# Graph-layer kernel: block-diagonal weight matmul, bias spread through the tensor engine, and re-planned startup and remainder loads

A Trainium2 kernel in raw Bass, reviewed for correctness before it was run.

## The reference

~~~python
import numpy as np
import jax
import jax.numpy as jnp
def _softmax(x, axis=-1):
    return jax.nn.softmax(x, axis=axis)
def _gelu(x):
    return jax.nn.gelu(x, approximate=True)
def _silu(x):
    return jax.nn.silu(x)
def _sigmoid(x):
    return jax.nn.sigmoid(x)
def _layernorm(x, axis=-1, eps=1e-05):
    m = jnp.mean(x, axis=axis, keepdims=True)
    v = jnp.var(x, axis=axis, keepdims=True)
    return (x - m) / jnp.sqrt(v + eps)
def _scatter_add(tgt, idx, src, axis=0):
    return tgt.at[idx].add(src)
def _segment_sum(src, seg, n):
    return jax.ops.segment_sum(src, seg, n)
kernel_name = 'mk_adj_preln_d1_adj_r2_53883b'
def setup_inputs(seed: int=0):
    np.random.seed(seed)
    _w = jnp.asarray
    def _rec_inputs():
        import jax
        import jax.numpy as jnp
        _gk = jax.random.key(seed)
        x = 8.953e-05 + 1 * jax.random.normal(jax.random.fold_in(_gk, 1), (5000, 64), jnp.float32)
        _w = (1.0 + jnp.arange(5000, dtype=jnp.float32)) ** (-0.5)
        _w = _w / _w.mean()
        _pij = jnp.clip(0.0032 * _w[:, None] * _w[None, :], 0.0, 1.0)
        _a = jax.random.uniform(jax.random.fold_in(_gk, 2), (5000, 5000)) < _pij
        _a = jnp.logical_or(_a, jnp.eye(5000, dtype=bool))
        _af = _a.astype(jnp.float32)
        _af = _af * jax.random.uniform(jax.random.fold_in(_gk, 3), (5000, 5000), jnp.float32, 0.05, 1)
        adj = _af
        return (x, adj)
    x, adj = _rec_inputs()
    def _L0_gnn_setup():
        import jax, jax.numpy as jnp
        import numpy as np
        N = 5000
        F = 64
        H = 64
        EPS = 1e-07
        key = jax.random.key(seed)
        k1, k2, k3, k4, k5 = jax.random.split(key, 5)
        x = jax.random.normal(k1, (N, F), dtype=jnp.float32)
        adj_matrix = jax.random.uniform(k2, (N, N), dtype=jnp.float32)
        num_neighbors = jax.random.uniform(k3, (N,), dtype=jnp.float32)
        fc_w = jax.random.normal(k4, (H, 2 * F), dtype=jnp.float32) / np.sqrt(2 * F)
        fc_b = jax.random.normal(k5, (H,), dtype=jnp.float32) * 0.01
        return {'x': x, 'adj_matrix': adj_matrix, 'num_neighbors': num_neighbors, 'fc_w': fc_w, 'fc_b': fc_b}
    _L0_gnn_all = _L0_gnn_setup()
    _L0_gnn_in = {k: v for k, v in _L0_gnn_all.items() if k in ('num_neighbors', 'fc_w', 'fc_b')}
    del _L0_gnn_all
    return {'x': x, 'adj': adj, 'L0_gnn_num_neighbors': _L0_gnn_in['num_neighbors'], 'L0_gnn_fc_w': _L0_gnn_in['fc_w'], 'L0_gnn_fc_b': _L0_gnn_in['fc_b']}
def reference(x, adj, L0_gnn_num_neighbors, L0_gnn_fc_w, L0_gnn_fc_b):
    import jax
    import jax.numpy as jnp
    def _L0_gnn_ref(x, adj_matrix, num_neighbors, fc_w, fc_b):
        import jax, jax.numpy as jnp
        import numpy as np
        N = 5000
        F = 64
        H = 64
        EPS = 1e-07
        neighbors = adj_matrix @ x
        neighbors = neighbors / (num_neighbors[:, None] + EPS)
        self_and_neighbor = jnp.concatenate([x, neighbors], axis=-1)
        out = self_and_neighbor @ fc_w.T + fc_b
        return jax.nn.relu(out)
    h = jnp.maximum(_layernorm(x, axis=-1), 0.0)
    x = x + _L0_gnn_ref(h, adj, L0_gnn_num_neighbors, L0_gnn_fc_w, L0_gnn_fc_b)
    return x
_drawn_inputs = setup_inputs
def setup_inputs(seed=0):
    import zlib
    import numpy as np
    out = dict(_drawn_inputs(seed))
    spreads = {}
    factors = {}
    for name, (base, spread) in spreads.items():
        noise = np.random.default_rng([zlib.crc32(name.encode()), seed]).standard_normal(out[name].shape)
        drawn = base * np.exp(spread * noise) if base else spread * noise
        out[name] = jnp.asarray(drawn.astype(out[name].dtype))
    for name, factor in factors.items():
        out[name] = (out[name] * factor).astype(out[name].dtype)
    return out
~~~

## The kernel before

This version passed the check below.

~~~python
from contextlib import ExitStack
import numpy as np
import concourse.bass as bass
from concourse import mybir
ALU = mybir.AluOpType
ACT = mybir.ActivationFunctionType
F32 = mybir.dt.float32
AX_X = mybir.AxisListType.X
LANES = 128
BLOCK = 512
RUN = BLOCK // LANES
HALF = 64
RAW = 32768
LANDINGS = 24
REM_STEP = 4
REM_GAP = 8
LN_EPS = 1e-5
DIV_EPS = 1e-7
P = 512
GROUPS = [(0, 4, 0), (4, 5, 2), (9, 1, 5)]
ALIGN = 1
BANK_BLOCKS = (0, 2, 4, 6, 8, 9)
STEPS = [(4, 4, 4, 4, 4, 4, 4, 4, 4, 4), (4, 2, 4, 4, 2, 4, 4, 2, 2, 1), (4, 4, 4, 4, 4, 4, 4, 2, 2, 1)]
RING = [(16, 0), (12, 6), (83, 59)]
def gnn_layer(nc, x, adj_groups, num_neighbors, fc_t, fc_b, out):
    N, F = x.shape
    assert F == HALF
    CH = N // LANES
    REM = N - CH * LANES
    TILES = CH + 1
    FULL = CH // RUN
    TAIL_RUN = CH - FULL * RUN
    TAIL0 = FULL * BLOCK
    REM0 = CH * LANES
    ROWS = FULL * RUN
    SIDE = (N - TAIL0) // 2
    LAST_LANES = SIDE // 2
    PAD0 = LAST_LANES // 32 * 32
    assert 0 < REM <= 32 and TAIL_RUN == RUN - 1 and TILES % (2 * RUN) == 0 and FULL % 2 and 4 * LAST_LANES == N - TAIL0
    G = len(GROUPS)
    BT = 2 * RUN
    SETS = TILES // BT
    PAIRS = FULL // 2
    LAST = PAIRS + 1
    ALONE = [n - m for m, n in zip(BANK_BLOCKS, BANK_BLOCKS[1:])].index(1)
    WIDTH = [v.shape[1] for v in adj_groups]
    WIDEST = max(WIDTH) // BLOCK
    def banks(g):
        return range(GROUPS[g][2], GROUPS[g + 1][2] if g + 1 < G else LAST + 1)
    def sides(g, b):
        w = SIDE if b == LAST else BLOCK // 2 if b == ALONE else BLOCK
        c = (BANK_BLOCKS[b] - GROUPS[g][0]) * BLOCK
        return [(0, c, w), (1, c + w, w)]
    LOADS = []
    for g in range(G):
        for m in range(FULL + 1):
            n = RUN if m < FULL else TAIL_RUN
            LOADS += [(g, m, i, min(n, i + STEPS[g][m])) for i in range(0, n, STEPS[g][m])]
    FIRST_LOAD = [[ld[0] for ld in LOADS].index(g) for g in range(G)]
    def place(n):
        g, m, i0, _ = LOADS[n]
        return (RING[g][1] + m * RUN + i0) % RING[g][0] * WIDTH[g]
    def place_end(n):
        return place(n) + (LOADS[n][3] - LOADS[n][2]) * WIDTH[LOADS[n][0]]
    def loads_before(n):
        over = [k + 1 for k in range(n) if place(k) < place_end(n) and place(n) < place_end(k)]
        return max(over + [n - LANDINGS + 1, 0])
    assert max(place_end(n) for n in range(len(LOADS))) <= RAW
    TURN_AFTER = {(0, 3): 1, (0, 7): 2, (0, 13): 3, (0, 21): 4}
    WEIGH_AFTER = {(0, 5): 1, (0, 11): 2, (0, 19): 3, (0, 27): 4}
    SPREAD_AFTER = (0, 38)
    REM_AFTER = {(0, 33): 0, (1, 11): 1, (2, 3): 2}
    FLIP_AFTER = {(1, 7): 0, (1, 9): 1, (2, 9): 2, (2, 13): 3, (2, 17): 4}
    PRELOAD_AFTER = (2, 25)
    LN_OPS = 8
    with ExitStack() as ctx:
        def sb(name, shape, dt=F32):
            return ctx.enter_context(nc.sbuf_tensor(name, shape, dt))
        def sem(name):
            return ctx.enter_context(nc.semaphore(name))
        raw = sb("raw", [LANES, RAW])
        adj_rem = sb("adj_rem", [LANES, WIDEST, BLOCK + REM_GAP])
        x_sb = sb("x_sb", [LANES, TILES, F])
        out_sb = sb("out_sb", [LANES, TILES, F])
        g_sb = sb("g_sb", [LANES, TILES, F])
        cen = sb("cen", [LANES, BT * F])
        h_pairs = [sb(f"h_pairs{i}", [LANES, BT * F]) for i in range(2)]
        ht = [sb(f"ht{i}", [LANES, BLOCK]) for i in range(2)]
        ht_rows = sb("ht_rows", [LANES, 2 * SIDE])
        ht_rem = sb("ht_rem", [LANES, LANES])
        rnn_bc = sb("rnn_bc", [LANES, SETS, BLOCK])
        sums = [sb(f"sums{i}", [LANES, BLOCK]) for i in range(2)]
        nn = sb("nn", [LANES, TILES])
        rnn = sb("rnn", [LANES, TILES])
        rnn_diag = [sb(f"rnn_diag{i}", [LANES, 2, BLOCK]) for i in range(2)]
        own_half = sb("own_half", [LANES, LANES])
        w_both = sb("w_both", [2 * F, 2 * F])
        bias = sb("bias", [LANES, F])
        ident = sb("ident", [LANES, LANES])
        ident_twice = sb("ident_twice", [LANES, F])
        ones = sb("ones", [LANES, HALF])
        mean = sb("mean", [LANES, BT])
        var = sb("var", [LANES, BT])
        std = sb("std", [LANES, BT])
        rstd = sb("rstd", [LANES, BT])
        warm = sb("warm", [LANES, 1])
        acc = [ctx.enter_context(nc.psum_tensor(f"acc{b}", [LANES, BLOCK], F32)) for b in range(LAST)]
        turned = ctx.enter_context(nc.psum_tensor("turned", [LANES, BLOCK], F32))
        y = [ctx.enter_context(nc.psum_tensor(f"y{s}", [LANES, BLOCK], F32)) for s in range(2)]
        acc.append(turned)
        x_cleared = sem("x_cleared")
        x_loaded = [sem("x_loaded_main"), sem("x_loaded_last")]
        nn_cleared = sem("nn_cleared")
        nn_loaded = sem("nn_loaded")
        weights_loaded = sem("weights_loaded")
        bias_loaded = sem("bias_loaded")
        landed = [sem(f"landed{k}") for k in range(LANDINGS)]
        rem_loaded = sem("rem_loaded")
        ln_dve = sem("ln_dve")
        ln_act = sem("ln_act")
        ident_cleared = sem("ident_cleared")
        ident_ready = sem("ident_ready")
        warm_ready = sem("warm_ready")
        rem_cleared = sem("rem_cleared")
        rnn_chain = sem("rnn_chain")
        diag_ready = sem("diag_ready")
        ones_ready = sem("ones_ready")
        halves_ready = sem("halves_ready")
        turned_done = sem("turned_done")
        turned_copied = sem("turned_copied")
        weighed = sem("weighed")
        g_copied = sem("g_copied")
        self_copied = sem("self_copied")
        spread_done = sem("spread_done")
        spread_copied = sem("spread_copied")
        load_used = sem("load_used")
        rem_used = sem("rem_used")
        scaled = sem("scaled")
        flipped = sem("flipped")
        summed = sem("summed")
        out_ready = sem("out_ready")
        stored = sem("stored")
        last_stored = sem("last_stored")
        def flat(v):
            return v.rearrange("p t f -> p (t f)")
        def blocks(v, m0, m1):
            return v[:, 0:ROWS, :].rearrange("p (i m) f -> p i (m f)", m=FULL)[:, :, m0 * F:m1 * F]
        def nodes(v, m0, m1):
            return v[0:TAIL0, :].rearrange("(p i m) f -> p i (m f)", i=RUN, m=FULL)[:, :, m0 * F:m1 * F]
        def tail(v):
            return v[0:LAST_LANES, ROWS:TILES, :].rearrange("p (s i) f -> p s (i f)", s=2)
        def tail_nodes(v):
            return v[TAIL0:N, :].rearrange("(s p i) f -> p s (i f)", s=2, i=2)
        def tail_half(v, i):
            return v[0:LAST_LANES, ROWS:TILES, :].rearrange("p (s i) f -> p i s f", s=2)[:, i, :, :]
        def split(v):
            return v.rearrange("p (i k) -> p i k", i=RUN)
        def tile_major(v, r=RUN):
            return v.rearrange("k (p i) -> k i p", i=r)
        def bcast(v):
            return v.unsqueeze(2).to_broadcast([LANES, v.shape[1], F])
        def loaded(n):
            return landed[n % LANDINGS], 16 * (n // LANDINGS) + 16
        block = ctx.enter_context(nc.Block())
        @block.sync
        def _(sp):
            def load(n):
                g, m, i0, i1 = LOADS[n]
                w = WIDTH[g]
                if loads_before(n):
                    sp.wait_ge(load_used, loads_before(n))
                r = RUN if m < FULL else TAIL_RUN
                rows = adj_groups[g][m * BLOCK:m * BLOCK + r * LANES, 0:w].rearrange("(p i) c -> p (i c)", i=r)
                sp.dma_start(raw[:, place(n):place_end(n)], rows[:, i0 * w:i1 * w]).then_inc(loaded(n)[0], 16)
            for k in range(2):
                r = slice(ROWS // 2 * k, ROWS // 2 * (k + 1))
                sp.dma_start(x_sb[:, r, :], x[0:TAIL0, :].rearrange("(p r) f -> p r f", r=ROWS)[:, r, :]
                             ).then_inc(x_loaded[0], 16)
            sp.wait_ge(x_cleared, 1)
            sp.dma_start(tail(x_sb), tail_nodes(x)).then_inc(x_loaded[1], 16)
            for n in range(len(LOADS)):
                load(n)
            sp.wait_ge(out_ready, LAST + 1)
            sp.dma_start(tail_nodes(out), tail(out_sb)).then_inc(last_stored, 16)
            sp.wait_ge(last_stored, 16)
        @block.gpsimd
        def _(pool):
            nc.gpsimd.memset(ident[:], 0.0).then_inc(ident_cleared, 1)
            pool.wait_ge(ident_cleared, 1)
            nc.gpsimd.affine_select(out=ident[:], in_=ident[:], compare_op=ALU.not_equal, fill=1.0, base=0,
                                    pattern=[[-1, LANES]], channel_multiplier=1).then_inc(ident_ready, 1)
            nc.gpsimd.memset(adj_rem[:], 0.0).then_inc(rem_cleared, 1)
            nc.gpsimd.memset(ones[:], 1.0).then_inc(ones_ready, 1)
            nc.gpsimd.memset(ht_rem[:], 0.0).then_inc(rem_cleared, 1)
            nc.gpsimd.memset(own_half[:], 0.0).then_inc(ones_ready, 1)
            pool.wait_ge(ones_ready, 2)
            for s in range(2):
                k = slice(s * HALF, (s + 1) * HALF)
                nc.gpsimd.memset(own_half[k, k], 1.0).then_inc(ones_ready, 1)
        @block.scalar
        def _(act):
            def load_rem(g):
                w = WIDTH[g]
                if g:
                    act.wait_ge(rem_used, g)
                else:
                    act.wait_ge(rem_cleared, 2)
                lanes = slice(0, REM * REM_STEP, REM_STEP)
                k = w // BLOCK
                if k:
                    act.dma_start(adj_rem[lanes, 0:k, 0:BLOCK],
                                  adj_groups[g][REM0:N, 0:w].rearrange("r (k c) -> r k c", k=k)).then_inc(rem_loaded, 16)
                else:
                    act.dma_start(adj_rem[lanes, 0, 0:w], adj_groups[g][REM0:N, 0:w]).then_inc(rem_loaded, 16)
            def load_weights():
                for s in range(2):
                    act.dma_start(w_both[s * F:(s + 1) * F, :].rearrange("r (k c) -> r k c", k=2),
                                  fc_t.rearrange("(k r) c -> r k c", k=2)).then_inc(weights_loaded, 16)
                act.dma_start(bias[:], fc_b.rearrange("(a f) -> a f", a=1).to_broadcast([LANES, F])
                              ).then_inc(bias_loaded, 16)
            def load_counts():
                act.wait_ge(nn_cleared, 1)
                act.dma_start(nn[:, 0:ROWS], num_neighbors[0:TAIL0].rearrange("(p r) -> p r", r=ROWS)
                              ).then_inc(nn_loaded, 16)
                act.dma_start(nn[0:LAST_LANES, ROWS:TILES].rearrange("p (s i) -> p s i", s=2),
                              num_neighbors[TAIL0:N].rearrange("(s p i) -> p s i", s=2, i=2)).then_inc(nn_loaded, 16)
            def ln_square(b):
                act.wait_ge(ln_dve, LN_OPS * b + 3)
                nc.scalar.activation(sums[0][:], cen[:], ACT.Square).then_inc(ln_act, 1)
            def ln_std(b):
                act.wait_ge(ln_dve, LN_OPS * b + 5)
                nc.scalar.activation(std[:], var[:], ACT.Sqrt).then_inc(ln_act, 1)
            def copy_turned(b):
                act.wait_ge(turned_done, b + 1)
                if b >= 2:
                    act.wait_ge(weighed, b - 1)
                if b == SETS - 1:
                    for s in range(2):
                        k = turned[HALF:LANES, :].rearrange("k (s i p) -> k s p i", s=2, i=2)[:, s, 0:LAST_LANES, :]
                        nc.scalar.activation(ht_rows[HALF:LANES, s * SIDE:(s + 1) * SIDE].rearrange("k (p i) -> k p i", i=2),
                                             k, ACT.Copy)
                    nc.scalar.activation(
                        ht_rem[HALF:LANES, 0:REM * REM_STEP].rearrange("k (p i z) -> k p i z", i=2, z=REM_STEP)[:, :, :, 0],
                        k[:, LAST_LANES - REM // 2:LAST_LANES, :], ACT.Copy)
                nc.scalar.activation(ht[b % 2][:], turned[:], ACT.Copy).then_inc(turned_copied, 1)
            def copy_g(b):
                act.wait_ge(weighed, b + 1)
                for s in range(2):
                    t0 = BT * b + RUN * s
                    nc.scalar.activation(g_sb[:, t0:t0 + RUN, :], split(y[s][:])[:, :, F:2 * F], ACT.Copy
                                         ).then_inc(g_copied, 1)
            def copy_spread(b):
                act.wait_ge(spread_done, b + 1)
                w = BLOCK if b != ALONE else BLOCK // 2 + SIDE
                nc.scalar.activation(rnn_bc[:, b, 0:w], y[b % 2][:, 0:w], ACT.Copy).then_inc(spread_copied, 1)
            def store(g):
                m0, m1 = GROUPS[g][0], GROUPS[g + 1][0]
                act.wait_ge(out_ready, banks(g)[-1] + 1)
                act.dma_start(nodes(out, m0, m1), blocks(out_sb, m0, m1)).then_inc(stored, 16)
            act.wait_ge(warm_ready, 1)
            nc.scalar.activation(std[:, 0:1], warm[:], ACT.Sqrt)
            load_weights()
            for b in range(SETS):
                ln_square(b)
                ln_std(b)
                if b == 0:
                    copy_turned(0)
                else:
                    copy_g(b - 1)
                    copy_turned(b)
                if b == 1:
                    load_counts()
                    load_rem(0)
            copy_g(SETS - 1)
            for b in range(SETS):
                copy_spread(b)
            load_rem(1)
            store(0)
            load_rem(2)
            store(1)
            act.wait_ge(stored, 32)
        @block.vector
        def _(dve):
            nc.vector.memset(warm[:], 1.0).then_inc(warm_ready, 1)
            nc.vector.memset(x_sb[PAD0:LANES, ROWS:TILES, :], 0.0).then_inc(x_cleared, 1)
            nc.vector.memset(nn[:], 1.0).then_inc(nn_cleared, 1)
            def parts(b):
                if b < PAIRS:
                    rows = x_sb[:, 0:ROWS, :].rearrange("p (i m) f -> p i m f", m=FULL)[:, :, 2 * b:2 * b + 2, :]
                    return [(rows, lambda v: v.rearrange("p (i s) -> p i s", s=2),
                             lambda v: v.rearrange("p (i s f) -> p i s f", s=2, f=F))]
                both = [x_sb[:, FULL - 1:ROWS:FULL, :], x_sb[:, ROWS:TILES, :]]
                return [(both[s], lambda v, s=s: v.rearrange("p (i s) -> p s i", s=2)[:, s, :],
                         lambda v, s=s: v.rearrange("p (i s f) -> p s i f", s=2, f=F)[:, s, :, :]) for s in range(2)]
            def normalize(b):
                base = LN_OPS * b
                dve.wait_ge(x_loaded[0], 32)
                if b == SETS - 1:
                    dve.wait_ge(x_loaded[1], 16)
                for rows, narrow, wide in parts(b):
                    last = nc.vector.tensor_reduce(narrow(mean[:]), rows, AX_X, ALU.add)
                last.then_inc(ln_dve, 1)
                dve.wait_ge(ln_dve, base + 1)
                nc.vector.tensor_scalar(mean[:], mean[:], 1.0 / F, None, ALU.mult).then_inc(ln_dve, 1)
                dve.wait_ge(ln_dve, base + 2)
                for rows, narrow, wide in parts(b):
                    m = narrow(mean[:])
                    last = nc.vector.tensor_tensor(wide(cen[:]), rows, m.unsqueeze(len(m.shape)).to_broadcast(list(rows.shape)),
                                                   ALU.subtract)
                last.then_inc(ln_dve, 1)
                dve.wait_ge(ln_act, 2 * b + 1)
                nc.vector.tensor_reduce(var[:], sums[0][:].rearrange("p (t f) -> p t f", f=F), AX_X, ALU.add
                                        ).then_inc(ln_dve, 1)
                dve.wait_ge(ln_dve, base + 4)
                nc.vector.tensor_scalar(var[:], var[:], 1.0 / F, LN_EPS, ALU.mult, ALU.add).then_inc(ln_dve, 1)
                dve.wait_ge(ln_act, 2 * b + 2)
                nc.vector.reciprocal(rstd[:], std[:]).then_inc(ln_dve, 1)
                dve.wait_ge(ln_dve, base + 6)
                c = cen[:].rearrange("p (t f) -> p t f", f=F)
                nc.vector.tensor_tensor(c, c, bcast(rstd[:]), ALU.mult).then_inc(ln_dve, 1)
                dve.wait_ge(ln_dve, base + 7)
                if b >= 2:
                    dve.wait_ge(turned_done, b - 1)
                nc.vector.tensor_scalar(h_pairs[b % 2][:], cen[:], 0.0, None, ALU.max).then_inc(ln_dve, 1)
            def add_bias(b):
                if b == 0:
                    dve.wait_ge(bias_loaded, 16)
                for s in range(2):
                    m = 2 * b + s
                    to = blocks(out_sb, m, m + 1) if m < FULL else out_sb[:, ROWS:TILES, :]
                    dve.wait_ge(g_copied, 2 * b + s + 1)
                    nc.vector.tensor_tensor(to, split(y[s][:])[:, :, 0:F],
                                            bias[:].unsqueeze(1).to_broadcast([LANES, RUN, F]),
                                            ALU.add).then_inc(self_copied, 1)
            def invert_neighbors():
                dve.wait_ge(nn_loaded, 32)
                nc.vector.tensor_scalar(nn[:], nn[:], DIV_EPS, None, ALU.add).then_inc(rnn_chain, 1)
                dve.wait_ge(rnn_chain, 1)
                nc.vector.reciprocal(rnn[:], nn[:]).then_inc(rnn_chain, 1)
            def expand(b):
                dve.wait_ge(rnn_chain, 2)
                if b >= 2:
                    dve.wait_ge(spread_done, b - 1)
                m = BANK_BLOCKS[b]
                to = rnn_diag[b % 2]
                if b != ALONE:
                    shape = [LANES, RUN, LANES]
                    for s in range(2):
                        last = nc.vector.tensor_tensor(split(to[:, s, :]), ident[:].unsqueeze(1).to_broadcast(shape),
                                                       rnn[:, m + s:ROWS:FULL].unsqueeze(2).to_broadcast(shape), ALU.mult)
                else:
                    dve.wait_ge(halves_ready, 1)
                    shape = [LANES, RUN, F]
                    nc.vector.tensor_tensor(split(to[:, 0, 0:BLOCK // 2]), ident_twice[:].unsqueeze(1).to_broadcast(shape),
                                            rnn[:, m:ROWS:FULL].unsqueeze(2).to_broadcast(shape), ALU.mult)
                    shape = [LANES, RUN, LAST_LANES]
                    last = nc.vector.tensor_tensor(split(to[:, 1, 0:2 * SIDE]),
                                                   ident[:, 0:LAST_LANES].unsqueeze(1).to_broadcast(shape),
                                                   rnn[:, ROWS:TILES].unsqueeze(2).to_broadcast(shape), ALU.mult)
                last.then_inc(diag_ready, 1)
            def prepare_halves():
                dve.wait_ge(ident_ready, 1)
                nc.vector.tensor_tensor(ident_twice[:], ident[:, 0:F], ident[:, F:2 * F], ALU.add).then_inc(halves_ready, 1)
                dve.wait_ge(ln_dve, LN_OPS * SETS)
                nc.vector.memset(cen[:], 0.0).then_inc(halves_ready, 1)
            def wait_sums(g, b):
                dve.wait_ge(load_used, (FIRST_LOAD + [len(LOADS)])[g + 1])
                dve.wait_ge(spread_copied, SETS)
            def scale(g, b):
                wait_sums(g, b)
                if b >= 2:
                    dve.wait_ge(flipped, b - 1)
                nc.vector.tensor_tensor(split(sums[b % 2][:]), tile_major(acc[b][:]), split(rnn_bc[:, b, :]),
                                        ALU.mult).then_inc(scaled, 1)
            def scale_alone(g):
                wait_sums(g, ALONE)
                dve.wait_ge(halves_ready, 2)
                for s in range(2):
                    k = slice(s * HALF, (s + 1) * HALF)
                    last = nc.vector.tensor_tensor(split(cen[k, :])[:, :, s * HALF:(s + 1) * HALF],
                                                   tile_major(acc[ALONE][k, 0:BLOCK // 2]),
                                                   split(rnn_bc[k, ALONE, 0:BLOCK // 2]), ALU.mult)
                last.then_inc(scaled, 1)
            def scale_last(g):
                wait_sums(g, LAST)
                dve.wait_ge(flipped, LAST)
                for i in range(2):
                    nc.vector.tensor_tensor(sums[0][:, i * LAST_LANES:(i + 1) * LAST_LANES],
                                            tile_major(acc[LAST][:, 0:SIDE], 2)[:, i, :],
                                            rnn_bc[:, ALONE, BLOCK // 2 + i * LAST_LANES:BLOCK // 2 + (i + 1) * LAST_LANES],
                                            ALU.mult).then_inc(scaled, 1)
            def finish(b):
                m0, m1 = BANK_BLOCKS[b], BANK_BLOCKS[b + 1]
                o, to_add = blocks(out_sb, m0, m1), blocks(x_sb, m0, m1)
                dve.wait_ge(flipped, b + 1)
                nc.vector.tensor_tensor(o, split(y[b % 2][:, 0:RUN * F * (m1 - m0)]), o, ALU.add).then_inc(summed, 1)
                dve.wait_ge(summed, b + 1)
                nc.vector.scalar_tensor_tensor(o, o, 0.0, to_add, ALU.max, ALU.add).then_inc(out_ready, 1)
            def finish_last():
                for i in range(2):
                    dve.wait_ge(flipped, LAST + i + 1)
                    done = nc.vector.scalar_tensor_tensor(
                        tail_half(out_sb, i), y[i][0:LAST_LANES, 0:2 * F].rearrange("p (s f) -> p s f", s=2), 0.0,
                        tail_half(x_sb, i), ALU.max, ALU.add)
                done.then_inc(out_ready, 1)
            normalize(0)
            normalize(1)
            add_bias(0)
            normalize(2)
            add_bias(1)
            normalize(3)
            add_bias(2)
            normalize(4)
            invert_neighbors()
            add_bias(3)
            prepare_halves()
            add_bias(4)
            for b in range(SETS):
                expand(b)
            for g in range(G - 1):
                for b in banks(g):
                    if b == ALONE:
                        scale_alone(g)
                    else:
                        scale(g, b)
                for b in banks(g):
                    finish(b)
            scale_last(G - 1)
            finish_last()
        @block.tensor
        def _(pe):
            def turn(b):
                pe.wait_ge(ln_dve, LN_OPS * (b + 1))
                if b:
                    pe.wait_ge(turned_copied, b)
                for i in range(RUN):
                    c = slice(i * LANES, (i + 1) * LANES)
                    last = nc.tensor.transpose(turned[:, c], h_pairs[b % 2][:, c], ident[:])
                last.then_inc(turned_done, 1)
            def weigh(b):
                pe.wait_ge(turned_copied, b + 1)
                if b:
                    pe.wait_ge(self_copied, 2 * b)
                for i in range(RUN):
                    for s in range(2):
                        k = slice(s * F, (s + 1) * F)
                        c = i * LANES
                        apart = b == SETS - 1 and s == 1
                        last = nc.tensor.matmul(y[s][:, c:c + (F if apart else 2 * F)], ht[b % 2][k, c:c + LANES],
                                                w_both[k, 0:F if apart else 2 * F], start=True, stop=True)
                        if apart:
                            h = ht_rows[k, i:REM0 - TAIL0:TAIL_RUN] if i < TAIL_RUN else ht_rem[k, :]
                            last = nc.tensor.matmul(y[s][:, c + F:c + 2 * F], h, w_both[k, F:2 * F],
                                                    start=True, stop=True)
                last.then_inc(weighed, 1)
            def spread(b):
                if b < 2:
                    pe.wait_ge(self_copied, 2 * SETS)
                else:
                    pe.wait_ge(spread_copied, b - 1)
                pe.wait_ge(diag_ready, b + 1)
                if b == ALONE:
                    nc.tensor.matmul(y[b % 2][:, 0:BLOCK // 2], own_half[:], rnn_diag[b % 2][:, 0, 0:BLOCK // 2],
                                     start=True, stop=True)
                for s in range(2):
                    k = slice(s * HALF, (s + 1) * HALF)
                    c, r = slice(0, BLOCK), rnn_diag[b % 2][:, s, :]
                    if b == ALONE:
                        c = slice(BLOCK // 2, BLOCK // 2 + SIDE)
                        r = rnn_diag[b % 2][:, 1, s * SIDE:(s + 1) * SIDE]
                    last = nc.tensor.matmul(y[b % 2][k, c], ones[:, 0:HALF], r, start=True, stop=True,
                                            tile_position=(0, s * HALF))
                last.then_inc(spread_done, 1)
            def multiply(n, i):
                g, m, i0, i1 = LOADS[n]
                t = m * RUN + i
                c = place(n) + (i - i0) * WIDTH[g]
                for b in banks(g):
                    for s, c0, width in sides(g, b):
                        last = nc.tensor.matmul(acc[b][s * HALF:(s + 1) * HALF, 0:width], g_sb[:, t, :],
                                                raw[:, c + c0:c + c0 + width], start=t == 0, stop=t == CH - 1,
                                                tile_position=(0, s * HALF))
                if i == i1 - 1:
                    last.then_inc(load_used, 1)
            def remainder(g):
                pe.wait_ge(rem_loaded, 16 * (g + 1))
                for b in banks(g):
                    for s, c0, width in sides(g, b):
                        c = c0 % BLOCK
                        last = nc.tensor.matmul(acc[b][s * HALF:(s + 1) * HALF, 0:width], g_sb[:, CH, :],
                                                adj_rem[:, c0 // BLOCK, c:c + width], start=False, stop=False,
                                                tile_position=(0, s * HALF))
                last.then_inc(rem_used, 1)
            def flip(b):
                pe.wait_ge(scaled, b + 1)
                if b < 2:
                    pe.wait_ge(spread_copied, SETS)
                else:
                    pe.wait_ge(out_ready, b - 1)
                for i in range(RUN):
                    c = slice(i * LANES, (i + 1) * LANES)
                    if b != ALONE:
                        last = nc.tensor.transpose(y[b % 2][:, c], sums[b % 2][:, c], ident[:])
                    else:
                        last = nc.tensor.matmul(y[b % 2][:, i * F:(i + 1) * F], cen[:, c], ident_twice[:],
                                                start=True, stop=True)
                last.then_inc(flipped, 1)
            def preload_self():
                pe.wait_ge(out_ready, LAST)
                for i in range(2):
                    nc.tensor.matmul(y[i][0:LAST_LANES, 0:2 * F].rearrange("p (s f) -> p s f", s=2),
                                     ident[0:LAST_LANES, 0:LAST_LANES], tail_half(out_sb, i), start=True, stop=False)
            def flip_last():
                for i in range(2):
                    pe.wait_ge(scaled, LAST + i + 1)
                    nc.tensor.matmul(y[i][0:LAST_LANES, 0:2 * F], sums[0][:, i * LAST_LANES:(i + 1) * LAST_LANES],
                                     ident[:], start=False, stop=True).then_inc(flipped, 1)
            pe.wait_ge(ident_ready, 1)
            turn(0)
            pe.wait_ge(weights_loaded, 32)
            weigh(0)
            for n in range(len(LOADS)):
                g, m, i0, i1 = LOADS[n]
                pe.wait_ge(*loaded(n))
                for i in range(i0, i1):
                    at = (g, m * RUN + i)
                    if g == 0 and at[1] % BT == 0:
                        pe.wait_ge(g_copied, 2 * (at[1] // BT + 1))
                    multiply(n, i)
                    if at in TURN_AFTER:
                        turn(TURN_AFTER[at])
                    if at in WEIGH_AFTER:
                        weigh(WEIGH_AFTER[at])
                    if at == SPREAD_AFTER:
                        pe.wait_ge(ones_ready, 4)
                        for b in range(SETS):
                            spread(b)
                    if at in REM_AFTER:
                        remainder(REM_AFTER[at])
                    if at in FLIP_AFTER:
                        flip(FLIP_AFTER[at])
                    if at == PRELOAD_AFTER:
                        preload_self()
            flip_last()
def kernel(x, adj, L0_gnn_num_neighbors, L0_gnn_fc_w, L0_gnn_fc_b):
    import concourse.bacc as _bacc
    from concourse.bass_utils import run_bass_kernel_spmd as _run
    x = np.ascontiguousarray(x)
    n, f = x.shape
    whole = n // P * P
    order = np.concatenate([np.arange(whole).reshape(P, whole // P).T.ravel(), np.arange(whole, n)])
    adj_t = np.asarray(adj)[order][:, order].T
    arrays = {"x": x}
    for g, (first, tiles, _) in enumerate(GROUPS):
        part = adj_t[:, first * P:(first + tiles) * P]
        arrays[f"adj_group{g}"] = np.ascontiguousarray(np.pad(part, ((0, 0), (0, -part.shape[1] % ALIGN))))
    arrays["num_neighbors"] = np.ascontiguousarray(L0_gnn_num_neighbors)
    arrays["fc_t"] = np.ascontiguousarray(np.asarray(L0_gnn_fc_w).T)
    arrays["fc_b"] = np.ascontiguousarray(L0_gnn_fc_b)
    nc = _bacc.Bacc("TRN2", target_bir_lowering=False, num_devices=1)
    ap = {k: nc.dram_tensor(k, v.shape, mybir.dt.from_np(v.dtype), kind="ExternalInput").ap() for k, v in arrays.items()}
    out = nc.dram_tensor("out", (n, f), F32, kind="ExternalOutput").ap()
    gnn_layer(nc, ap["x"], [ap[f"adj_group{g}"] for g in range(len(GROUPS))], ap["num_neighbors"], ap["fc_t"],
              ap["fc_b"], out)
    r = _run(nc, [arrays], core_ids=[0])
    return r.results[0]["out"]
~~~

## The change

The change shortens the start of the kernel and makes its small transfers cheaper. Each pair of node tiles is now weighted by one full-depth matmul against a block-diagonal weight tile, instead of two half-depth ones. The bias arrives as a single row and is broadcast by a matmul with ones into a PSUM bank that is still idle. The tail of x is split so that most of it need not wait for the padding memset, and the eight remainder rows are placed sixteen lanes apart, with the narrow banks' columns loaded as two halves.

~~~diff
--- before.py
+++ after.py
@@ -11,9 +11,9 @@
 RUN = BLOCK // LANES
 HALF = 64
 RAW = 32768
 LANDINGS = 24
-REM_STEP = 4
+REM_STEP = 16
 REM_GAP = 8
 LN_EPS = 1e-5
 DIV_EPS = 1e-7
 P = 512
@@ -72,8 +72,9 @@
     REM_AFTER = {(0, 33): 0, (1, 11): 1, (2, 3): 2}
     FLIP_AFTER = {(1, 7): 0, (1, 9): 1, (2, 9): 2, (2, 13): 3, (2, 17): 4}
     PRELOAD_AFTER = (2, 25)
     LN_OPS = 8
+    REM_LOADS = [sum(1 + (w > BLOCK and w % (2 * BLOCK) > 0) for w in WIDTH[:g + 1]) for g in range(G)]
     with ExitStack() as ctx:
         def sb(name, shape, dt=F32):
             return ctx.enter_context(nc.sbuf_tensor(name, shape, dt))
         def sem(name):
@@ -93,13 +94,14 @@
         nn = sb("nn", [LANES, TILES])
         rnn = sb("rnn", [LANES, TILES])
         rnn_diag = [sb(f"rnn_diag{i}", [LANES, 2, BLOCK]) for i in range(2)]
         own_half = sb("own_half", [LANES, LANES])
-        w_both = sb("w_both", [2 * F, 2 * F])
+        w_both = sb("w_both", [2 * F, 2, 2 * F])
+        bias_row = sb("bias_row", [LANES, F])
+        ones = sb("ones", [LANES, LANES])
         bias = sb("bias", [LANES, F])
         ident = sb("ident", [LANES, LANES])
         ident_twice = sb("ident_twice", [LANES, F])
-        ones = sb("ones", [LANES, HALF])
         mean = sb("mean", [LANES, BT])
         var = sb("var", [LANES, BT])
         std = sb("std", [LANES, BT])
         rstd = sb("rstd", [LANES, BT])
@@ -111,10 +113,14 @@
         x_cleared = sem("x_cleared")
         x_loaded = [sem("x_loaded_main"), sem("x_loaded_last")]
         nn_cleared = sem("nn_cleared")
         nn_loaded = sem("nn_loaded")
+        weights_cleared = sem("weights_cleared")
         weights_loaded = sem("weights_loaded")
+        bias_cleared = sem("bias_cleared")
         bias_loaded = sem("bias_loaded")
+        bias_spread = sem("bias_spread")
+        bias_copied = sem("bias_copied")
         landed = [sem(f"landed{k}") for k in range(LANDINGS)]
         rem_loaded = sem("rem_loaded")
         ln_dve = sem("ln_dve")
         ln_act = sem("ln_act")
@@ -156,8 +162,14 @@
         def split(v):
             return v.rearrange("p (i k) -> p i k", i=RUN)
         def tile_major(v, r=RUN):
             return v.rearrange("k (p i) -> k i p", i=r)
+        def halves(v):
+            return v.rearrange("p (s c) -> p s c", s=2)
+        def weighed_tiles(i):
+            return y[i // 2][:, i % 2 * 4 * F:(i % 2 + 1) * 4 * F]
+        def weighed_parts(k, part):
+            return y[k][:].rearrange("p (i s q f) -> p i s q f", i=2, s=2, q=2)[:, :, :, part, :]
         def bcast(v):
             return v.unsqueeze(2).to_broadcast([LANES, v.shape[1], F])
         def loaded(n):
             return landed[n % LANDINGS], 16 * (n // LANDINGS) + 16
@@ -171,14 +183,20 @@
                     sp.wait_ge(load_used, loads_before(n))
                 r = RUN if m < FULL else TAIL_RUN
                 rows = adj_groups[g][m * BLOCK:m * BLOCK + r * LANES, 0:w].rearrange("(p i) c -> p (i c)", i=r)
                 sp.dma_start(raw[:, place(n):place_end(n)], rows[:, i0 * w:i1 * w]).then_inc(loaded(n)[0], 16)
-            for k in range(2):
+            def load_x(k):
                 r = slice(ROWS // 2 * k, ROWS // 2 * (k + 1))
                 sp.dma_start(x_sb[:, r, :], x[0:TAIL0, :].rearrange("(p r) f -> p r f", r=ROWS)[:, r, :]
                              ).then_inc(x_loaded[0], 16)
-            sp.wait_ge(x_cleared, 1)
-            sp.dma_start(tail(x_sb), tail_nodes(x)).then_inc(x_loaded[1], 16)
+            load_x(0)
+            load_x(1)
+            sp.dma_start(tail(x_sb)[0:PAD0], tail_nodes(x)[0:PAD0]).then_inc(x_loaded[1], 16)
+            sp.wait_ge(weights_cleared, 1)
+            for s in range(2):
+                k = slice(s * F, (s + 1) * F)
+                sp.dma_start(w_both[k, s, :].rearrange("r (k c) -> r k c", k=2), fc_t.rearrange("(k r) c -> r k c", k=2)
+                             ).then_inc(weights_loaded, 16)
             for n in range(len(LOADS)):
                 load(n)
             sp.wait_ge(out_ready, LAST + 1)
             sp.dma_start(tail_nodes(out), tail(out_sb)).then_inc(last_stored, 16)
@@ -188,13 +206,14 @@
             nc.gpsimd.memset(ident[:], 0.0).then_inc(ident_cleared, 1)
             pool.wait_ge(ident_cleared, 1)
             nc.gpsimd.affine_select(out=ident[:], in_=ident[:], compare_op=ALU.not_equal, fill=1.0, base=0,
                                     pattern=[[-1, LANES]], channel_multiplier=1).then_inc(ident_ready, 1)
+            nc.gpsimd.memset(bias_row[:], 0.0).then_inc(bias_cleared, 1)
+            nc.gpsimd.memset(ones[:], 1.0).then_inc(bias_cleared, 1)
             nc.gpsimd.memset(adj_rem[:], 0.0).then_inc(rem_cleared, 1)
-            nc.gpsimd.memset(ones[:], 1.0).then_inc(ones_ready, 1)
             nc.gpsimd.memset(ht_rem[:], 0.0).then_inc(rem_cleared, 1)
             nc.gpsimd.memset(own_half[:], 0.0).then_inc(ones_ready, 1)
-            pool.wait_ge(ones_ready, 2)
+            pool.wait_ge(ones_ready, 1)
             for s in range(2):
                 k = slice(s * HALF, (s + 1) * HALF)
                 nc.gpsimd.memset(own_half[k, k], 1.0).then_inc(ones_ready, 1)
         @block.scalar
@@ -204,21 +223,22 @@
                 if g:
                     act.wait_ge(rem_used, g)
                 else:
                     act.wait_ge(rem_cleared, 2)
+                rows = adj_groups[g][REM0:N, 0:w]
                 lanes = slice(0, REM * REM_STEP, REM_STEP)
-                k = w // BLOCK
+                k = w // (2 * BLOCK) * 2
                 if k:
                     act.dma_start(adj_rem[lanes, 0:k, 0:BLOCK],
-                                  adj_groups[g][REM0:N, 0:w].rearrange("r (k c) -> r k c", k=k)).then_inc(rem_loaded, 16)
-                else:
-                    act.dma_start(adj_rem[lanes, 0, 0:w], adj_groups[g][REM0:N, 0:w]).then_inc(rem_loaded, 16)
-            def load_weights():
-                for s in range(2):
-                    act.dma_start(w_both[s * F:(s + 1) * F, :].rearrange("r (k c) -> r k c", k=2),
-                                  fc_t.rearrange("(k r) c -> r k c", k=2)).then_inc(weights_loaded, 16)
-                act.dma_start(bias[:], fc_b.rearrange("(a f) -> a f", a=1).to_broadcast([LANES, F])
-                              ).then_inc(bias_loaded, 16)
+                                  rows[:, 0:k * BLOCK].rearrange("r (k c) -> r k c", k=k)).then_inc(rem_loaded, 16)
+                if w > k * BLOCK:
+                    act.dma_start(halves(adj_rem[lanes, k, :])[:, :, 0:(w - k * BLOCK) // 2],
+                                  rows[:, k * BLOCK:w].rearrange("r (s c) -> r s c", s=2)).then_inc(rem_loaded, 16)
+            def load_few():
+                act.wait_ge(bias_cleared, 1)
+                act.dma_start(bias_row[0:1, :], fc_b.rearrange("(a f) -> a f", a=1)).then_inc(bias_loaded, 16)
+                act.wait_ge(x_cleared, 1)
+                act.dma_start(tail(x_sb)[PAD0:LAST_LANES], tail_nodes(x)[PAD0:LAST_LANES]).then_inc(x_loaded[1], 16)
             def load_counts():
                 act.wait_ge(nn_cleared, 1)
                 act.dma_start(nn[:, 0:ROWS], num_neighbors[0:TAIL0].rearrange("(p r) -> p r", r=ROWS)
                               ).then_inc(nn_loaded, 16)
@@ -244,12 +264,11 @@
                         k[:, LAST_LANES - REM // 2:LAST_LANES, :], ACT.Copy)
                 nc.scalar.activation(ht[b % 2][:], turned[:], ACT.Copy).then_inc(turned_copied, 1)
             def copy_g(b):
                 act.wait_ge(weighed, b + 1)
-                for s in range(2):
-                    t0 = BT * b + RUN * s
-                    nc.scalar.activation(g_sb[:, t0:t0 + RUN, :], split(y[s][:])[:, :, F:2 * F], ACT.Copy
-                                         ).then_inc(g_copied, 1)
+                to = g_sb[:, BT * b:BT * (b + 1), :].rearrange("p (s i) f -> p i s f", s=2)
+                for k in range(2):
+                    nc.scalar.activation(to[:, 2 * k:2 * k + 2, :, :], weighed_parts(k, 1), ACT.Copy).then_inc(g_copied, 1)
             def copy_spread(b):
                 act.wait_ge(spread_done, b + 1)
                 w = BLOCK if b != ALONE else BLOCK // 2 + SIDE
                 nc.scalar.activation(rnn_bc[:, b, 0:w], y[b % 2][:, 0:w], ACT.Copy).then_inc(spread_copied, 1)
@@ -258,9 +277,9 @@
                 act.wait_ge(out_ready, banks(g)[-1] + 1)
                 act.dma_start(nodes(out, m0, m1), blocks(out_sb, m0, m1)).then_inc(stored, 16)
             act.wait_ge(warm_ready, 1)
             nc.scalar.activation(std[:, 0:1], warm[:], ACT.Sqrt)
-            load_weights()
+            load_few()
             for b in range(SETS):
                 ln_square(b)
                 ln_std(b)
                 if b == 0:
@@ -282,8 +301,9 @@
         @block.vector
         def _(dve):
             nc.vector.memset(warm[:], 1.0).then_inc(warm_ready, 1)
             nc.vector.memset(x_sb[PAD0:LANES, ROWS:TILES, :], 0.0).then_inc(x_cleared, 1)
+            nc.vector.memset(w_both[:], 0.0).then_inc(weights_cleared, 1)
             nc.vector.memset(nn[:], 1.0).then_inc(nn_cleared, 1)
             def parts(b):
                 if b < PAIRS:
                     rows = x_sb[:, 0:ROWS, :].rearrange("p (i m) f -> p i m f", m=FULL)[:, :, 2 * b:2 * b + 2, :]
@@ -295,9 +315,9 @@
             def normalize(b):
                 base = LN_OPS * b
                 dve.wait_ge(x_loaded[0], 32)
                 if b == SETS - 1:
-                    dve.wait_ge(x_loaded[1], 16)
+                    dve.wait_ge(x_loaded[1], 32)
                 for rows, narrow, wide in parts(b):
                     last = nc.vector.tensor_reduce(narrow(mean[:]), rows, AX_X, ALU.add)
                 last.then_inc(ln_dve, 1)
                 dve.wait_ge(ln_dve, base + 1)
@@ -323,16 +343,19 @@
                     dve.wait_ge(turned_done, b - 1)
                 nc.vector.tensor_scalar(h_pairs[b % 2][:], cen[:], 0.0, None, ALU.max).then_inc(ln_dve, 1)
             def add_bias(b):
                 if b == 0:
-                    dve.wait_ge(bias_loaded, 16)
-                for s in range(2):
-                    m = 2 * b + s
-                    to = blocks(out_sb, m, m + 1) if m < FULL else out_sb[:, ROWS:TILES, :]
-                    dve.wait_ge(g_copied, 2 * b + s + 1)
-                    nc.vector.tensor_tensor(to, split(y[s][:])[:, :, 0:F],
-                                            bias[:].unsqueeze(1).to_broadcast([LANES, RUN, F]),
-                                            ALU.add).then_inc(self_copied, 1)
+                    dve.wait_ge(bias_spread, 1)
+                    nc.vector.tensor_copy(bias[:], acc[ALONE][:, 0:F]).then_inc(bias_copied, 1)
+                    dve.wait_ge(bias_copied, 1)
+                for k in range(2):
+                    dve.wait_ge(g_copied, 2 * b + k + 1)
+                    for s in range(2):
+                        m = 2 * b + s
+                        to = blocks(out_sb, m, m + 1) if m < FULL else out_sb[:, ROWS:TILES, :]
+                        last = nc.vector.tensor_tensor(to[:, 2 * k:2 * k + 2, :], weighed_parts(k, 0)[:, :, s, :],
+                                                       bias[:].unsqueeze(1).to_broadcast([LANES, 2, F]), ALU.add)
+                    last.then_inc(self_copied, 1)
             def invert_neighbors():
                 dve.wait_ge(nn_loaded, 32)
                 nc.vector.tensor_scalar(nn[:], nn[:], DIV_EPS, None, ALU.add).then_inc(rnn_chain, 1)
                 dve.wait_ge(rnn_chain, 1)
@@ -440,19 +463,18 @@
             def weigh(b):
                 pe.wait_ge(turned_copied, b + 1)
                 if b:
                     pe.wait_ge(self_copied, 2 * b)
+                apart = b == SETS - 1
+                w = 3 * F if apart else 4 * F
                 for i in range(RUN):
-                    for s in range(2):
-                        k = slice(s * F, (s + 1) * F)
-                        c = i * LANES
-                        apart = b == SETS - 1 and s == 1
-                        last = nc.tensor.matmul(y[s][:, c:c + (F if apart else 2 * F)], ht[b % 2][k, c:c + LANES],
-                                                w_both[k, 0:F if apart else 2 * F], start=True, stop=True)
-                        if apart:
-                            h = ht_rows[k, i:REM0 - TAIL0:TAIL_RUN] if i < TAIL_RUN else ht_rem[k, :]
-                            last = nc.tensor.matmul(y[s][:, c + F:c + 2 * F], h, w_both[k, F:2 * F],
-                                                    start=True, stop=True)
+                    c = i * LANES
+                    last = nc.tensor.matmul(weighed_tiles(i)[:, 0:w], ht[b % 2][:, c:c + LANES], flat(w_both[:])[:, 0:w],
+                                            start=True, stop=True)
+                    if apart:
+                        h = ht_rows[F:LANES, i:REM0 - TAIL0:TAIL_RUN] if i < TAIL_RUN else ht_rem[F:LANES, :]
+                        last = nc.tensor.matmul(weighed_tiles(i)[:, w:4 * F], h, w_both[F:LANES, 1, F:2 * F],
+                                                start=True, stop=True)
                 last.then_inc(weighed, 1)
             def spread(b):
                 if b < 2:
                     pe.wait_ge(self_copied, 2 * SETS)
@@ -482,15 +504,16 @@
                                                 tile_position=(0, s * HALF))
                 if i == i1 - 1:
                     last.then_inc(load_used, 1)
             def remainder(g):
-                pe.wait_ge(rem_loaded, 16 * (g + 1))
+                pe.wait_ge(rem_loaded, 16 * REM_LOADS[g])
                 for b in banks(g):
                     for s, c0, width in sides(g, b):
-                        c = c0 % BLOCK
-                        last = nc.tensor.matmul(acc[b][s * HALF:(s + 1) * HALF, 0:width], g_sb[:, CH, :],
-                                                adj_rem[:, c0 // BLOCK, c:c + width], start=False, stop=False,
-                                                tile_position=(0, s * HALF))
+                        k = adj_rem[:, c0 // BLOCK, 0:BLOCK]
+                        if width < BLOCK:
+                            k = halves(adj_rem[:, (c0 - s * width) // BLOCK, :])[:, s, 0:width]
+                        last = nc.tensor.matmul(acc[b][s * HALF:(s + 1) * HALF, 0:width], g_sb[:, CH, :], k,
+                                                start=False, stop=False, tile_position=(0, s * HALF))
                 last.then_inc(rem_used, 1)
             def flip(b):
                 pe.wait_ge(scaled, b + 1)
                 if b < 2:
@@ -514,15 +537,20 @@
                 for i in range(2):
                     pe.wait_ge(scaled, LAST + i + 1)
                     nc.tensor.matmul(y[i][0:LAST_LANES, 0:2 * F], sums[0][:, i * LAST_LANES:(i + 1) * LAST_LANES],
                                      ident[:], start=False, stop=True).then_inc(flipped, 1)
+            pe.wait_ge(bias_loaded, 16)
+            pe.wait_ge(bias_cleared, 2)
+            nc.tensor.matmul(acc[ALONE][:, 0:F], ones[:], bias_row[:], start=True, stop=True).then_inc(bias_spread, 1)
             pe.wait_ge(ident_ready, 1)
             turn(0)
             pe.wait_ge(weights_loaded, 32)
             weigh(0)
             for n in range(len(LOADS)):
                 g, m, i0, i1 = LOADS[n]
                 pe.wait_ge(*loaded(n))
+                if n == FIRST_LOAD[1]:
+                    pe.wait_ge(bias_copied, 1)
                 for i in range(i0, i1):
                     at = (g, m * RUN + i)
                     if g == 0 and at[1] % BT == 0:
                         pe.wait_ge(g_copied, 2 * (at[1] // BT + 1))
@@ -531,9 +559,9 @@
                         turn(TURN_AFTER[at])
                     if at in WEIGH_AFTER:
                         weigh(WEIGH_AFTER[at])
                     if at == SPREAD_AFTER:
-                        pe.wait_ge(ones_ready, 4)
+                        pe.wait_ge(ones_ready, 3)
                         for b in range(SETS):
                             spread(b)
                     if at in REM_AFTER:
                         remainder(REM_AFTER[at])
~~~

## The check

The check is the build for the chip, then a run in the instruction-level simulator with its race detector on. The run must end, and the outputs must be finite and agree with the reference within bounds. The ways it can end:

A. it passes
B. a data race: two accesses to the same memory (SBUF, PSUM or DRAM) that nothing orders, a PSUM bank conflict among them
C. a semaphore race: a wait that different increments can meet, or an increment or clear that is not ordered with a wait and can change what the wait sees
D. deadlock or hang: instructions wait on each other for ever, whether the build finds the cycle, the simulator stops, or the run times out
E. NaN or inf turns up in an output or on the way
F. wrong values: finite, but they differ from the reference by more than the check allows
G. a read of memory that was never written or still holds another tile's data, or an access out of bounds
H. the build refuses the kernel: no space, an operand or instruction that the hardware rules do not allow, or a check of the builder such as low-precision accumulation
I. the chip stops the program with an error

## The review, before the run

Constants: CH=39, REM=8, FULL=9, ROWS=36, SIDE=196, LAST_LANES=98, PAD0=96. WIDTH is [2048, 2560, 392], LAST=5, ALONE=4.

**Bias path and `acc[ALONE]`.** This deserves the least trust, because it borrows an accumulator bank.
- Pool clears `bias_row`, which raises `bias_cleared` to 1, then fills `ones`, which raises it to 2. ACT waits for 1 before its row DMA. PE waits for `bias_loaded` 16 and `bias_cleared` 2.
- The wait for 1 sits between two increments of one in-order engine. `g_copied` on ACT and `scaled` on DVE already rely on that form.
- DVE copies bank 4 after `bias_spread` and raises `bias_copied`. It waits on that itself before reading `bias`.
- Bank 4 is next written by group 1. `if n == FIRST_LOAD[1]: pe.wait_ge(bias_copied, 1)` guards it, and group 0 touches only banks 0 and 1. The bits left by the bias matmul are reset by `start=t == 0`.
- PE's wait for `bias_loaded` cannot deadlock, since the bias DMA depends only on Pool and on the DVE warm-up.

**Weights.** `w_both` is zeroed by DVE. SP waits `weights_cleared` 1 before both DMAs, and PE waits `weights_loaded` 32. Partitions 0–63 fill slot 0 and partitions 64–127 fill slot 1, so the flat 256 columns are self0, neigh0, self1, neigh1. The off-diagonal zeros meet finite `ht` values, because the padded lanes of `x_sb` are zero and LN adds eps.

**`y` layout.**
- `weighed_tiles(i)` puts tiles 0–1 in y0 and tiles 2–3 in y1, 256 columns each, inside one bank.
- `weighed_parts` decodes the same (i s q f). `copy_g` writes tile 8b+4s+i, the old order.
- In the last set w=192, and the separate matmul fills columns 192–255 from `ht_rows` or `ht_rem`. Every group has start and stop set, so a later bit clear in the bank harms nothing.
- `g_copied` and `self_copied` still rise by two per set, so the waits `2*b`, `2*SETS` and `2*(at[1]//BT+1)` hold. DVE reads y[k] only after ACT's copy of y[k].

**Tail of x.** SP loads partitions 0–95, disjoint from the memset at 96–127, so it needs no wait. ACT loads 96–97 after `x_cleared`. The two DMAs add 32, and `dve.wait_ge(x_loaded[1], 32)` requires both. The same wait orders DVE's memset before its own read of the padding.

**Remainder.**
- Lanes are 0,16,…,112. `ht_rem[…, 0:128]` splits into p=4, i=2, z=16, so node r lands in column 16r, matching the DMA. Other lanes stay zero from the memsets.
- DMAs per group: 2048 gives k=4 and no rest, so 1. 2560 gives k=4 plus a 512 rest, so 2. 392 gives k=0, so 1.
- `REM_LOADS` is therefore [1, 3, 4], and PE waits 16, 48, 64.
- Bank 4 reads chunk (2304−256)//512=4 for side 1, and chunk 4 for side 0. The halves are 260 apart and 256 wide. Bank 5 reads chunk 0, width 196. Both match the loads.
- Reuse of `adj_rem` is held by `rem_used`.

**Pool semaphores.** `ones_ready` now counts own_half plus two squares, 3 in all. PE waits 3, and Pool waits 1 before overwriting. `ones` is covered by PE's earlier `bias_cleared` wait.

**Space.** The tensors total about 206 KiB per partition, roughly 1 KiB more than before, against about 208 KiB usable by the Trainium skill's SBUF page. PSUM still has eight banks.

**Shapes.** The ACT and DVE patterns have at most three free dimensions. The matmul with operands starting at partition 64 existed before. Every matmul output fits one bank.

**Numerics.** Extra zero products and a multiplication by one change nothing material.

No suspicion stays open. The residual doubts are how the detector treats the mid-count wait on `bias_cleared`, and the added SBUF.

Chances: A 0.91, B 0.02, C 0.02, D 0.01, E 0.005, F 0.015, G 0.005, H 0.01, I 0.005.

Forecast: A

## The result

The version passed the check. It also gave the right result on a Trainium2 chip.

## Which parts matter

Each of these was run through the same check:

- the change without its part at lines 299 to 454 (from `dve.wait_ge(x_loaded[1], 16)`) of the kernel before: was refused by the build ("IndexError: slice (Some(0), Some(128), None) for dimension 1 is out of range [0, 2] for [128, 2, 128] /   line 589, in kernel: gnn_layer(nc, ap["x"], [ap[f"adj_group{g}"] for g in range(len(GROUPS))], ap["num_neighbors"], ap["fc_t"], /   line 450, in gnn_layer: @block.tensor")
- the change without its part at lines 486 to 535 (from `pe.wait_ge(rem_loaded, 16 * (g + 1))`) of the kernel before: deadlocked ("DeadlockException: Deadlock detected! / simulate(): machine quiescent with 45 timeline(s) still parked — deadlock: /   core 0 I-1103: parked on SemWait { wait: SyncWait { sync_type: semaphore, id: 96, ant_name: Some("barrier_Pool_Activation_PE_DVE_SP_gather"), wait_mode: sem_ge_imm, wait_value: Some(4), wait_reg: None }, receive_overhead_ns: 8 }")

## Why

The check passed, and the version also gave the right result on a Trainium2 chip. The reasons below come from the code. The two runs with a part left out test only some of them.

**Weights and their consumer.** `w_both` is now `[2 * F, 2, 2 * F]`, zeroed by DVE. SP waits `weights_cleared` and then loads the two diagonal blocks. `pe.wait_ge(weights_loaded, 32)` covers both DMAs.
- The zeros are needed because each paired matmul contracts over all 128 partitions. Without the memset, the off-diagonal blocks would be unwritten bytes, which the simulator fills with NaN (not run).
- The run without lines 299 to 454 kept the old `weigh`. The build refused it with "slice (Some(0), Some(128), None) for dimension 1 is out of range [0, 2]". Tile shape and matmul must therefore change together. That run does not test the `x_loaded[1]` wait of 32 in the same part, because the build stopped first.

**Layout of `y`.** `weighed_tiles` puts tiles 0–1 in `y[0]` and tiles 2–3 in `y[1]`, 256 columns each. `weighed_parts` reads them back as (i s q f). DVE waits `g_copied` before it reads the same bank, and the next `weigh(b)` waits `self_copied` at `2*b`. Decoding with i and s exchanged would have given finite wrong values (not run).

**Bias in `acc[ALONE]`.** PE writes the bank, DVE waits `bias_spread`, copies, and raises `bias_copied`. The rows of `bias_row` below row 0 are zero from Pool, so the product with ones is the bias on every partition.
- Group 1 writes bank 4 only after PE has waited `bias_copied`. That wait is a second lock. `weigh(1)`, after (0, 5), already needs `self_copied` at 2, which `add_bias(0)` reaches only after DVE's own wait on `bias_copied`.

**The run without lines 486 to 535 deadlocked.** That part holds the bias matmul, the only increment of `bias_spread`. In code order:
- DVE reaches `add_bias(0)` after `normalize(1)` and parks on `bias_spread`.
- PE, past `weigh(0)` and `turn(1)`, reaches `weigh(1)` and waits `self_copied` at 2, which DVE would raise later in `add_bias(0)`. PE waits for DVE.
- The old `pe.wait_ge(ones_ready, 4)` comes later, at (0, 38). It could not be met either, because only three increments remain.

The printed message shows one of 45 parked timelines, which waits on a barrier of all five engines, so this chain is read from the code.

**Remainder.** `REM_LOADS` is [1, 3, 4], giving waits of 16, 48 and 64. Each is the full count issued so far, because `load_rem(g)` for later g waits `rem_used`. The old `16 * (g + 1)` would have let the remainder of group 1 start at 32 of 48, before both DMAs had surely landed (not run alone; the deadlock above comes first).
- Node r sits in lane 16r of `adj_rem` and column 16r of `ht_rem`, since both use `REM_STEP`.
- Banks 4 and 5 read halves 260 columns apart, as loaded.

**Tail of x.** SP loads partitions 0–95 and the memset covers 96–127, so they do not overlap. ACT waits `x_cleared` before loading 96–97.

**Space.** The tensors total about 206 KiB per partition, and the build accepted them.

No run shows which single wait or increment is indispensable, since each run left out several edits together; that the missing increment of `bias_spread` is enough for the deadlock is read from the code.

## On a chip

The Trainium skill's PSUM page says two engines on one bank and quadrant at once raise an error on the chip, so the PE and DVE uses of `acc[ALONE]` for the bias rest on the `bias_spread`, `bias_copied` and `self_copied` waits in the code. The chip run gave the right result, but nothing shown says how many runs were made or whether other timings were met.

## The review in hindsight

The forecast was right. What decided it was counting the changed semaphores against their waits: `REM_LOADS` as [1, 3, 4], `ones_ready` as 3, `x_loaded[1]` as 32, and decoding the `y` layout and the 16-lane remainder.

Two arguments were thinner than they read. The wait on `bias_cleared` at 1 was closed by comparison with ACT and DVE semaphores, although the increments come from Pool, whose eight cores may run apart between consecutive instructions. The better reason is in the skill's GPSIMD page: an instruction completes only when all eight cores have signalled, and a core starts the next instruction after its share of the last. By that account the second memset does not complete before the first.

The line at `FIRST_LOAD[1]` was named as the guard of bank 4, without noting that `self_copied` in `weigh(1)` already orders that reuse. Neither point changed the outcome.

## What to carry to other kernels

When a change moves work from one engine to another, list every semaphore whose increments move or are new, and follow each waiter in code order. Here, leaving out the part with the bias matmul stopped the whole kernel. When one DMA becomes two, recompute each later wait as the full cumulative count, since an intermediate value does not tell which bytes have landed. When a tile changes shape, change every indexer with it; here the build caught the old indexing.
